# Rebalancing the pipelined four-layer GNN kernel: work moved between Scalar, Vector and Pool engines, stage lags and orders changed, the bf16 edge copy removed

A Trainium2 kernel in raw Bass, reviewed for correctness before it was run.

## The reference

~~~python
import numpy as np
import jax
import jax.numpy as jnp
def _softmax(x, axis=-1):
    return jax.nn.softmax(x, axis=axis)
def _gelu(x):
    return jax.nn.gelu(x, approximate=True)
def _silu(x):
    return jax.nn.silu(x)
def _sigmoid(x):
    return jax.nn.sigmoid(x)
def _layernorm(x, axis=-1, eps=1e-05):
    m = jnp.mean(x, axis=axis, keepdims=True)
    v = jnp.var(x, axis=axis, keepdims=True)
    return (x - m) / jnp.sqrt(v + eps)
def _scatter_add(tgt, idx, src, axis=0):
    return tgt.at[idx].add(src)
def _segment_sum(src, seg, n):
    return jax.ops.segment_sum(src, seg, n)
kernel_name = 'mk_adj_preln_d4_adj_r2_8bc050'
def setup_inputs(seed: int=0):
    np.random.seed(seed)
    _w = jnp.asarray
    def _rec_inputs():
        import jax
        import jax.numpy as jnp
        _gk = jax.random.key(seed)
        x = -0.0002928 + 1 * jax.random.normal(jax.random.fold_in(_gk, 1), (32, 256, 128), jnp.float32)
        _w = (1.0 + jnp.arange(256, dtype=jnp.float32)) ** (-0.5)
        _w = _w / _w.mean()
        _pij = jnp.clip(0.03125 * _w[:, None] * _w[None, :], 0.0, 1.0)
        _a = jax.random.uniform(jax.random.fold_in(_gk, 2), (32, 256, 256)) < _pij
        adj = _a.astype(jnp.int32)
        return (x, adj)
    x, adj = _rec_inputs()
    def _L0_gnn_setup():
        import jax, jax.numpy as jnp
        import numpy as np
        ALPHA = 0.2
        NEG_BIG = -9000000000000000.0
        key = jax.random.key(seed)
        k1, k2, k3, k4 = jax.random.split(key, 4)
        B, N, Fin, Fout = (8, 1024, 128, 128)
        h = jax.random.normal(k1, (B, N, Fin), dtype=jnp.float32)
        adj = jax.random.randint(k2, (B, N, N), 0, 2, dtype=jnp.int32)
        W = jax.random.normal(k3, (Fin, Fout), dtype=jnp.float32) * 0.05
        a = jax.random.normal(k4, (2 * Fout, 1), dtype=jnp.float32) * 0.05
        return {'h': h, 'adj': adj, 'W': W, 'a': a}
    _L0_gnn_all = _L0_gnn_setup()
    _L0_gnn_in = {k: v for k, v in _L0_gnn_all.items() if k in ('W', 'a')}
    del _L0_gnn_all
    def _L1_gnn_setup():
        import jax, jax.numpy as jnp
        import numpy as np
        NEG_INF = -9000000000000000.0
        LEAKY_SLOPE = 0.2
        key = jax.random.key(seed)
        k1, k2, k3, k4, k5, k6 = jax.random.split(key, 6)
        B, N, D = (256, 200, 128)
        hidden = jax.random.normal(k1, (B, N, D), dtype=jnp.float32)
        adj = jax.random.randint(k2, (B, N, N), 0, 5, dtype=jnp.int32)
        a0 = jax.random.normal(k3, (D,), dtype=jnp.float32)
        a1 = jax.random.normal(k4, (D,), dtype=jnp.float32)
        a2 = jax.random.normal(k5, (D,), dtype=jnp.float32)
        a3 = jax.random.normal(k6, (D,), dtype=jnp.float32)
        return {'hidden': hidden, 'adj': adj, 'a0': a0, 'a1': a1, 'a2': a2, 'a3': a3}
    _L1_gnn_all = _L1_gnn_setup()
    _L1_gnn_in = {k: v for k, v in _L1_gnn_all.items() if k in ('a0', 'a1', 'a2', 'a3')}
    del _L1_gnn_all
    def _L2_gnn_setup():
        import jax, jax.numpy as jnp
        import numpy as np
        B, N, D_IN, D_OUT, R = (8, 1024, 128, 128, 4)
        key = jax.random.key(seed)
        k1, k2, k3, k4 = jax.random.split(key, 4)
        x = jax.random.normal(k1, (B, N, D_IN), dtype=jnp.float32)
        adj = jnp.zeros((1,), dtype=jnp.float32)
        relation = jax.random.randint(k2, (B, N, N), 0, R + 1, dtype=jnp.int32)
        weight = jax.random.normal(k3, (R, D_IN, D_OUT), dtype=jnp.float32) * 0.05
        bias = jax.random.normal(k4, (D_OUT,), dtype=jnp.float32) * 0.05
        return {'x': x, 'adj': adj, 'relation': relation, 'weight': weight, 'bias': bias}
    _L2_gnn_all = _L2_gnn_setup()
    _L2_gnn_in = {k: v for k, v in _L2_gnn_all.items() if k in ('adj', 'weight', 'bias')}
    del _L2_gnn_all
    def _L3_gnn_setup():
        import jax, jax.numpy as jnp
        import numpy as np
        ALPHA = 0.2
        NEG_BIG = -9000000000000000.0
        key = jax.random.key(seed)
        k1, k2, k3, k4 = jax.random.split(key, 4)
        B, N, Fin, Fout = (16, 512, 128, 128)
        h = jax.random.normal(k1, (B, N, Fin), dtype=jnp.float32)
        adj = jax.random.randint(k2, (B, N, N), 0, 2, dtype=jnp.int32)
        def xavier(k, shape, gain=1.414):
            fan_in, fan_out = (shape[0], shape[1])
            bound = gain * np.sqrt(6.0 / (fan_in + fan_out))
            return jax.random.uniform(k, shape, jnp.float32, -bound, bound)
        W = xavier(k3, (Fin, Fout))
        a = xavier(k4, (2 * Fout, 1))
        return {'h': h, 'adj': adj, 'W': W, 'a': a}
    _L3_gnn_all = _L3_gnn_setup()
    _L3_gnn_in = {k: v for k, v in _L3_gnn_all.items() if k in ('W', 'a')}
    del _L3_gnn_all
    return {'x': x, 'adj': adj, 'L0_gnn_W': _L0_gnn_in['W'], 'L0_gnn_a': _L0_gnn_in['a'], 'L1_gnn_a0': _L1_gnn_in['a0'], 'L1_gnn_a1': _L1_gnn_in['a1'], 'L1_gnn_a2': _L1_gnn_in['a2'], 'L1_gnn_a3': _L1_gnn_in['a3'], 'L2_gnn_adj': _L2_gnn_in['adj'], 'L2_gnn_weight': _L2_gnn_in['weight'], 'L2_gnn_bias': _L2_gnn_in['bias'], 'L3_gnn_W': _L3_gnn_in['W'], 'L3_gnn_a': _L3_gnn_in['a']}
def reference(x, adj, L0_gnn_W, L0_gnn_a, L1_gnn_a0, L1_gnn_a1, L1_gnn_a2, L1_gnn_a3, L2_gnn_adj, L2_gnn_weight, L2_gnn_bias, L3_gnn_W, L3_gnn_a):
    import jax
    import jax.numpy as jnp
    def _L0_gnn_ref(h, adj, W, a):
        import jax, jax.numpy as jnp
        import numpy as np
        ALPHA = 0.2
        NEG_BIG = -9000000000000000.0
        Wh = jnp.einsum('bni,io->bno', h, W)
        Fout = W.shape[1]
        a1 = a[:Fout, 0]
        a2 = a[Fout:, 0]
        s1 = Wh @ a1
        s2 = Wh @ a2
        e = s1[:, :, None] + s2[:, None, :]
        e = jnp.where(e > 0, e, ALPHA * e)
        e = jnp.where(adj > 0, e, NEG_BIG)
        attention = jax.nn.softmax(e, axis=-1)
        h_prime = jnp.einsum('bij,bjo->bio', attention, Wh)
        return h_prime
    def _L1_gnn_ref(hidden, adj, a0, a1, a2, a3):
        import jax, jax.numpy as jnp
        import numpy as np
        NEG_INF = -9000000000000000.0
        LEAKY_SLOPE = 0.2
        def edge_score(a):
            s = jnp.einsum('bid,bjd->bij', hidden * a, hidden)
            return jax.nn.leaky_relu(s, LEAKY_SLOPE)
        e0, e1, e2, e3 = (edge_score(a0), edge_score(a1), edge_score(a2), edge_score(a3))
        alpha = jnp.where(adj == 1, e0, NEG_INF)
        alpha = jnp.where(adj == 2, e1, alpha)
        alpha = jnp.where(adj == 3, e2, alpha)
        alpha = jnp.where(adj == 4, e3, alpha)
        alpha = jax.nn.softmax(alpha, axis=-1)
        return jnp.matmul(alpha, hidden)
    def _L2_gnn_ref(x, adj, relation, weight, bias):
        import jax, jax.numpy as jnp
        import numpy as np
        B, N, D_IN, D_OUT, R = (8, 1024, 128, 128, 4)
        rel_ids = jnp.arange(1, weight.shape[0] + 1, dtype=relation.dtype)
        masks = (relation[None] == rel_ids[:, None, None, None]).astype(x.dtype)
        h = jnp.einsum('rbnm,bmd->rbnd', masks, x)
        y = jnp.einsum('rbnd,rdo->bno', h, weight)
        return y + bias
    def _L3_gnn_ref(h, adj, W, a):
        import jax, jax.numpy as jnp
        import numpy as np
        ALPHA = 0.2
        NEG_BIG = -9000000000000000.0
        Fout = W.shape[1]
        Wh = jnp.einsum('bnf,fo->bno', h, W)
        a1, a2 = (a[:Fout, 0], a[Fout:, 0])
        f1 = Wh @ a1
        f2 = Wh @ a2
        e = jax.nn.leaky_relu(f1[:, :, None] + f2[:, None, :], negative_slope=ALPHA)
        attention = jnp.where(adj > 0, e, jnp.float32(NEG_BIG))
        attention = jax.nn.softmax(attention, axis=2)
        h_prime = jnp.einsum('bij,bjo->bio', attention, Wh)
        return jax.nn.elu(h_prime)
    h = jnp.maximum(_layernorm(x, axis=-1), 0.0)
    x = x + _L0_gnn_ref(h, adj, L0_gnn_W, L0_gnn_a)
    h = jnp.maximum(_layernorm(x, axis=-1), 0.0)
    x = x + _L1_gnn_ref(h, adj, L1_gnn_a0, L1_gnn_a1, L1_gnn_a2, L1_gnn_a3)
    h = jnp.maximum(_layernorm(x, axis=-1), 0.0)
    x = x + _L2_gnn_ref(h, L2_gnn_adj, adj, L2_gnn_weight, L2_gnn_bias)
    h = jnp.maximum(_layernorm(x, axis=-1), 0.0)
    x = x + _L3_gnn_ref(h, adj, L3_gnn_W, L3_gnn_a)
    return x
_drawn_inputs = setup_inputs
def setup_inputs(seed=0):
    import zlib
    import numpy as np
    out = dict(_drawn_inputs(seed))
    spreads = {}
    factors = {'L0_gnn_a': 3.266, 'L2_gnn_bias': 3.512}
    for name, (base, spread) in spreads.items():
        noise = np.random.default_rng([zlib.crc32(name.encode()), seed]).standard_normal(out[name].shape)
        drawn = base * np.exp(spread * noise) if base else spread * noise
        out[name] = jnp.asarray(drawn.astype(out[name].dtype))
    for name, factor in factors.items():
        out[name] = (out[name] * factor).astype(out[name].dtype)
    return out
~~~

## The kernel before

This version passed the check below.

Parts that the change does not touch are left out, as marked.

~~~python
import numpy as np
import concourse.bass as bass
from concourse import mybir
from contextlib import ExitStack
B, N, D = 32, 256, 128
P = 128
T = N // P
R = 4
EPS = 1e-5
SLOPE = 0.2
BIG = 2.0 ** 53
SLOTS = 8
ROUNDS = B // SLOTS
STEPS_A_ROUND = 4 * SLOTS
ALL, ATTEND, GATS, MULTI_REL, RGCN_REL = (0, 1, 2, 3), (0, 1, 3), (0, 3), (1,), (2,)
NOT_LAST, NOT_MULTI, FIRST, LAST = (0, 1, 2), (0, 2, 3), (0,), (3,)
LAG_MAX = 7
PEELED = LAG_MAX + 2
def nth(rnd, layers, layer, k):
    return rnd * (len(layers) * SLOTS) + (layers.index(layer) * SLOTS + k + 1)
def opening(rnd, layer, k, banks):
    return isinstance(rnd, int) and rnd == 0 and layer == 0 and k < banks
def pipeline(eng, stages):
    def step(s, rnd, before):
        for stage, lag, layers in stages:
            i, r = (s - lag, rnd) if s >= lag else (s - lag + STEPS_A_ROUND, before)
            layer, k = divmod(i, SLOTS)
            if r is not None and layer in layers:
                stage(r, layer, k)
    for s in range(PEELED):
# ... lines 31 to 40 left out
GAT = ["stats", "aggr", "eps", "rstd", "norm", "xT", "hT", "wh", "v", "z", "relu", "e", "exp",
       "pT", "pTs", "pv", "rinv", "res"]
MULTI = (["stats", "aggr", "eps", "rstd", "norm", "h", "xT", "hT", "fill"]
         + [s + str(r) for r in range(R) for s in ("haT", "s", "pick")]
         + ["relu", "e", "exp", "pT", "pTs", "pv", "rinv", "res"])
RGCN = (["stats", "aggr", "eps", "rstd", "norm", "h"]
        + [s + str(r) for r in range(R) for s in ("m", "mh", "mhT")] + ["y", "xb", "res"])
STEPS = (["none", "rel", "relT", "masks"] + ["0" + s for s in GAT] + ["1" + s for s in MULTI]
         + ["2" + s for s in RGCN] + ["3" + s for s in GAT]
         + ["3ye", "3m", "3w", "3out"])
AT = {s: i + 1 for i, s in enumerate(STEPS)}
def gat_stack(nc, x, adj, w0, a0, m0, m1, m2, m3, w2, b2, w3, a3, out):
    f32, bf16, i32 = mybir.dt.float32, mybir.dt.bfloat16, mybir.dt.int32
    ALU = mybir.AluOpType
    ACT = mybir.ActivationFunctionType
# ... lines 56 to 59 left out
    with ctx:
        def sb(name, shape, dt=f32):
            return ctx.enter_context(nc.sbuf_tensor(name, shape, dt))
        def sem(name):
            return ctx.enter_context(nc.semaphore(name))
        ident = sb("ident", [P, P])
        ident_bf = sb("ident_bf", [P, P], bf16)
        negdiag = sb("negdiag", [P, P], bf16)
        w_gat = [sb("w_gat0", [P, D + 2]), sb("w_gat3", [P, D + 2])]
# ... lines 69 to 72 left out
        w_rel = sb("w_rel", [P, R, D])
        bias = sb("bias", [P, D])
        minus_half = sb("minus_half", [P, T])
        eps = sb("eps", [P, T])
        bias_t = sb("bias_t", [P, T, D])
        ones = sb("ones", [P, 1])
        xin = sb("xin", [P, SLOTS, T, D])
        x1 = sb("x1", [P, SLOTS, T, D])
        edges = sb("edges", [P, SLOTS, T, N], i32)
        absent = sb("absent", [P, SLOTS, T, N])
        edges_bf = sb("edges_bf", [P, SLOTS, T, N], bf16)
        h = sb("h", [P, SLOTS, T, D])
        xb = sb("xb", [P, SLOTS, T, D])
        result = sb("result", [P, SLOTS, T, D])
        st = sb("st", [P, SLOTS, T, 6])
        mv = sb("mv", [P, SLOTS, T, 2])
        ve = sb("ve", [P, SLOTS, T])
        rs = sb("rs", [P, SLOTS, T])
        nb = sb("nb", [P, SLOTS, T])
        neg_max = sb("neg_max", [P, SLOTS, T])
        total = sb("total", [P, SLOTS, T])
        rinv = sb("rinv", [P, SLOTS, T])
        hT = sb("hT", [P, 2, N])
        haT = sb("haT", [P, 2, N])
        val = sb("val", [P, 4, T, D + 2])
        edgesT = sb("edgesT", [P, 2, T, N])
        upper = sb("upper", [P, 2, T, N])
        neg_s = sb("neg_s", [P, 2, T, N])
        prob = sb("prob", [P, 2, T, N])
        pT = sb("pT", [P, 2, T, N])
        mhT = sb("mhT", [P, 4, N])
        expy = sb("expy", [P, 2, T, D])
        other = sb("other", [P, T * N], i32)
        other_f = sb("other_f", [P, T * N])
# ... lines 107 to 138 left out
        bank = [ctx.enter_context(nc.psum_tensor(f"bank{i}", [P, 512], f32)) for i in range(8)]
        ps_x = bank[0][:, 0:N]
        ps_v = bank[1][:, 0:T * (D + 2)].rearrange("p (t c) -> p t c", t=T)
        ps_z = bank[2][:, :].rearrange("p (t n) -> p t n", t=T)
        ps_p = bank[3][:, :].rearrange("p (t n) -> p t n", t=T)
        ps_o = bank[4][:, 0:T * D].rearrange("p (t d) -> p t d", t=T)
        ps_w = bank[6][:, :]
        ps_rel = bank[5][:, 0:N].bitcast(bf16).rearrange("p (t n) -> p t n", t=T)
        def bank_x(k):
            return bank[0][:, 0:N]
        def bank_v(k):
            return bank[1][:, 0:T * (D + 2)].rearrange("p (t c) -> p t c", t=T)
        def bank_edgesT(k):
            return bank[1][:, 0:N].bitcast(bf16).rearrange("p (t n) -> p t n", t=T)
        def bank_z(k):
            return bank[2 + k % 2][:, :].rearrange("p (t n) -> p t n", t=T)
        def bank_p(k):
            return bank[4 + k % 2][:, :].rearrange("p (t n) -> p t n", t=T)
        def bank_o(k):
            return bank[6 + k % 2][:, 0:T * D].rearrange("p (t d) -> p t d", t=T)
        x_loaded = [sem(f"x_loaded{k}") for k in range(SLOTS)]
        edges_loaded = [sem(f"edges_loaded{k}") for k in range(SLOTS)]
        stored = [sem(f"stored{k}") for k in range(SLOTS)]
        absent_ready = sem("absent_ready")
        edges_bf_ready = sem("edges_bf_ready")
        edges_checked = sem("edges_checked")
        stats_ready = sem("stats_ready")
        mv_ready = sem("mv_ready")
        ve_ready = sem("ve_ready")
        rs_ready = sem("rs_ready")
        nb_ready = sem("nb_ready")
        h_ready = sem("h_ready")
        hT_put = sem("hT_put")
        hT_ready = sem("hT_ready")
        haT_ready = sem("haT_ready")
        v_put = sem("v_put")
        v_ready = sem("v_ready")
        z_put = sem("z_put")
        r_ready = sem("r_ready")
        rm_ready = sem("rm_ready")
        z_taken = sem("z_taken")
        p_ready = sem("p_ready")
        pT_put = sem("pT_put")
        pT_ready = sem("pT_ready")
        o_put = sem("o_put")
        rinv_ready = sem("rinv_ready")
        expy_ready = sem("expy_ready")
        expm_ready = sem("expm_ready")
# ... lines 187 to 204 left out
        G = len(STEPS)
        CONSTS = 16 * 16
        block = ctx.enter_context(nc.Block())
        @block.sync
        def _(sp):
            for k in range(SLOTS):
                sp.dma_start(xin[:, k].rearrange("p t d -> p (t d)"), x_v[k]).then_inc(x_loaded[k], 16)
                sp.dma_start(edges[:, k].rearrange("p t n -> p (t n)"), adj_v[k]).then_inc(edges_loaded[k], 16)
                if k == 0:
                    sp.dma_start(bias_t[:, 0, :], b2.rearrange("(o d) -> o d", o=1).to_broadcast([P, D])).then_inc(loaded, 16)
# ... lines 215 to 220 left out
            for r in range(R):
                sp.dma_start(w_rel[:, r, :], w2[r, :, :]).then_inc(loaded, 16)
            sp.dma_start(bias[:, :], b2.rearrange("(o d) -> o d", o=1).to_broadcast([P, D])).then_inc(loaded, 16)
            def load(rnd, k):
                g = bass.ds(rnd * SLOTS + k, 1)
                sp.dma_start(xin[:, k].rearrange("p t d -> p (t d)"),
                             x_v[g].rearrange("o p n -> (o p) n")).then_inc(x_loaded[k], 16)
                sp.dma_start(edges[:, k].rearrange("p t n -> p (t n)"),
                             adj_v[g].rearrange("o p n -> (o p) n")).then_inc(edges_loaded[k], 16)
            def store(rnd, k):
                sp.wait_ge(result_ready, nth(rnd, LAST, 3, k))
                sp.sem_inc(sp_passed, 1)
                sp.dma_start(out_v[bass.ds(rnd * SLOTS + k, 1)].rearrange("o p n -> (o p) n"),
                             result[:, k].rearrange("p t d -> p (t d)")).then_inc(stored[k], 16)
            for k in range(SLOTS):
                sp.sem_inc(stored[k], 16)
            with sp.Fori(0, ROUNDS - 1) as rnd:
                for k in range(SLOTS):
                    sp.wait_ge(o_taken, nth(rnd, ALL, 0, k))
                    sp.sem_inc(sp_passed, 1)
                    sp.wait_ge(edges_bf_ready, nth(rnd, FIRST, 0, k))
                    sp.wait_ge(edges_checked, nth(rnd, FIRST, 0, k))
                    sp.sem_inc(sp_passed, 1)
                    load(rnd + 1, k)
                for k in range(SLOTS):
                    store(rnd, k)
            for k in range(SLOTS):
                store(ROUNDS - 1, k)
            for k in range(SLOTS):
                sp.wait_ge(stored[k], 16 * (ROUNDS + 1))
            sp.wait_ge(flag_ready, 1)
            with sp.If(sp.value_load(flag[0:1, 0:1], min_val=0, max_val=P) > 0):
                sp.sem_inc(g_step, 1)
                sp.sem_inc(g_stored, 16)
                with sp.Fori(0, B) as g:
                    sp.wait_ge(g_step, g * G + 1)
# ... lines 257 to 262 left out
        def _(pool):
            pool.memset(ident[:, :], 0.0).then_inc(ident_ready, 1)
            pool.memset(ident_bf[:, :], 0.0).then_inc(ident_ready, 1)
            pool.memset(negdiag[:, :], 0.0).then_inc(ident_ready, 1)
            pool.wait_ge(ident_ready, 3)
            for m, value in ((ident, 1.0), (ident_bf, 1.0), (negdiag, -BIG)):
                pool.affine_select(out=m[:, :], in_=m[:, :], compare_op=ALU.not_equal, fill=value, base=0,
                                   pattern=[[-1, P]], channel_multiplier=1).then_inc(ident_ready, 1)
# ... lines 271 to 273 left out
            pool.wait_ge(ident_ready, 9)
            def inverse_deviation(rnd, layer, k):
                pool.wait_ge(mv_ready, nth(rnd, ALL, layer, k))
                pool.tensor_tensor(ve[:, k], mv[:, k, :, 1], eps[:, :], ALU.add).then_inc(ve_ready, 1)
                pool.wait_ge(ve_ready, nth(rnd, ALL, layer, k))
                pool.tensor_tensor(rs[:, k], ve[:, k], minus_half[:, :], ALU.pow).then_inc(rs_ready, 1)
            def drown_absent(rnd, layer, k):
                pool.wait_ge(absent_ready, nth(rnd, FIRST, 0, k))
                pool.wait_ge(r_ready, nth(rnd, ATTEND, layer, k))
                pool.tensor_tensor(upper[:, k % 2], upper[:, k % 2], absent[:, k], ALU.add).then_inc(rm_ready, 1)
            def edges_to_bf16(rnd, layer, k):
                pool.wait_ge(edges_loaded[k], rnd * 16 + 16)
                if not (isinstance(rnd, int) and rnd == 0):
                    pool.wait_ge(v_put, nth(rnd - 1, NOT_MULTI, 2, k))
                pool.sem_inc(pool_passed, 1)
                for t in range(T):
                    last = pool.tensor_copy(edges_bf[:, k, t].rearrange("p (u q) -> p u q", u=T),
                                            edges[:, k, t].rearrange("p (q u) -> p u q", u=T))
                last.then_inc(edges_bf_ready, 1)
            def add_bias(rnd, layer, k):
                pool.wait_ge(o_taken, nth(rnd, ALL, 1, k))
                pool.tensor_tensor(xb[:, k], x1[:, k], bias_t[:, :, :], ALU.add).then_inc(xb_ready, 1)
            pool.wait_ge(loaded, CONSTS)
            pool.tensor_copy(bias_t[:, 1, :], bias_t[:, 0, :]).then_inc(pool_consts, 1)
            pool.wait_ge(pool_consts, 1)
            pipeline(pool, [(inverse_deviation, 1, ALL), (drown_absent, 3, ATTEND),
                            (edges_to_bf16, 1, FIRST), (add_bias, 2, RGCN_REL)])
            pool.wait_ge(flag_ready, 1)
            with pool.If(pool.value_load(flag[0:1, 0:1], min_val=0, max_val=P) > 0):
                with pool.Fori(0, B) as g:
                    for layer in range(4):
                        pool.wait_ge(g_step, g * G + AT[f"{layer}eps"])
                        pool.sem_inc(pool_passed, 1)
                        pool.tensor_scalar(gve[:, :], gmv[:, :, 1], EPS, None, ALU.add).then_inc(g_step, 1)
                        pool.wait_ge(g_step, g * G + AT[f"{layer}rstd"])
                        pool.tensor_tensor(grs[:, :], gve[:, :], minus_half[:, :], ALU.pow).then_inc(g_step, 1)
        @block.scalar
        def _(act):
            def turn(g, name):
                act.wait_ge(g_step, g * G + AT[name])
            def softmax_steps(g, layer, s1):
                turn(g, f"{layer}relu")
                for t in range(T):
                    src = ps_z[:, t, :] if s1 else gz[:, t, :]
                    last = act.activation(gr[:, t, :], src, ACT.Relu,
                                          bias=gv[:, t, D:D + 1] if s1 else 0.0, scale=(1 - SLOPE) / SLOPE)
                last.then_inc(g_step, 1)
                turn(g, f"{layer}exp")
                for t in range(T):
                    last = act.activation(gp[:, t, :], ge[:, t, :], ACT.Exp, bias=gnm[:, t:t + 1], scale=-1.0,
                                          accum_out=gsum[:, t:t + 1])
                last.then_inc(g_step, 1)
                turn(g, f"{layer}pTs")
                act.activation(gpT[:, :, :], ps_p, ACT.Copy).then_inc(g_step, 1)
            act.wait_ge(wT_done, 2)
            for i in range(2):
                last = act.activation(w_gatT[i][:, :], ps_w[:, i * D:(i + 1) * D], ACT.Copy)
            last.then_inc(wT_ready, 1)
            def normalize(rnd, layer, k):
                act.wait_ge(nb_ready, nth(rnd, ALL, layer, k))
                src = xin if layer == 0 else x1
                for t in range(T):
                    last = act.activation(h[:, k, t], src[:, k, t], ACT.Relu, bias=nb[:, k, t:t + 1],
                                          scale=rs[:, k, t:t + 1])
                last.then_inc(h_ready, 1)
            def take_hT(rnd, layer, k):
                act.wait_ge(hT_put, nth(rnd, ATTEND, layer, k))
                act.activation(hT[:, k % 2], bank_x(k), ACT.Copy).then_inc(hT_ready, 1)
            def take_v(rnd, layer, k):
                act.wait_ge(v_put, nth(rnd, NOT_MULTI, layer, k))
                if layer == 2:
                    act.activation(edgesT[:, k % 2], bank_edgesT(k), ACT.Copy).then_inc(v_ready, 1)
                else:
                    act.activation(val[:, k % 4], bank_v(k), ACT.Copy).then_inc(v_ready, 1)
            def upper_part(rnd, layer, k):
                act.wait_ge(z_put, nth(rnd, ALL, layer, k))
                if layer == 1:
                    act.activation(upper[:, k % 2], bank_z(k), ACT.Relu, scale=(1 - SLOPE) / SLOPE).then_inc(r_ready, 1)
                else:
                    for t in range(T):
                        last = act.activation(upper[:, k % 2, t], bank_z(k)[:, 0], ACT.Relu,
                                              bias=val[:, k % 4, t, D:D + 1], scale=(1 - SLOPE) / SLOPE)
                    last.then_inc(r_ready, 1)
            def exponentials(rnd, layer, k):
                act.wait_ge(z_taken, nth(rnd, ALL, layer, k))
                for t in range(T):
                    last = act.activation(prob[:, k % 2, t], neg_s[:, k % 2, t], ACT.Exp, bias=neg_max[:, k, t:t + 1],
                                          scale=-1.0, accum_out=total[:, k, t:t + 1])
                last.then_inc(p_ready, 1)
            def take_pT(rnd, layer, k):
                act.wait_ge(pT_put, nth(rnd, ATTEND, layer, k))
                act.activation(pT[:, k % 2], bank_p(k), ACT.Copy).then_inc(pT_ready, 1)
            def elu_exponential(rnd, layer, k):
                act.wait_ge(o_put, nth(rnd, ALL, layer, k))
                act.wait_ge(rinv_ready, nth(rnd, ATTEND, layer, k))
                for t in range(T):
                    last = act.activation(expy[:, k % 2, t], bank_o(k)[:, t], ACT.Exp, scale=rinv[:, k, t:t + 1])
                last.then_inc(expy_ready, 1)
            pipeline(act, [(take_pT, 5, ATTEND), (upper_part, 3, ATTEND), (take_hT, 2, ATTEND),
                           (exponentials, 4, ATTEND), (elu_exponential, 6, LAST), (take_v, 2, NOT_MULTI),
                           (normalize, 1, ALL)])
            act.wait_ge(flag_ready, 1)
            with act.If(act.value_load(flag[0:1, 0:1], min_val=0, max_val=P) > 0):
                with act.Fori(0, B) as g:
                    for layer in range(4):
                        if layer in (0, 3):
                            turn(g, f"{layer}hT")
                            act.activation(ghT[:, :], ps_x, ACT.Relu).then_inc(g_step, 1)
                            turn(g, f"{layer}v")
                            act.activation(gv[:, :, :], ps_v, ACT.Copy).then_inc(g_step, 1)
                            softmax_steps(g, layer, True)
                        elif layer == 1:
                            turn(g, "1hT")
                            act.activation(ghT[:, :], ps_x, ACT.Relu).then_inc(g_step, 1)
                            softmax_steps(g, layer, False)
                        else:
                            for r in range(R):
                                turn(g, f"2mhT{r}")
                                act.activation(gmhT[:, r, :], ps_z[:, 0, :], ACT.Copy).then_inc(g_step, 1)
                    turn(g, "3ye")
                    act.activation(gE[:, :, :], gy[:, :, :], ACT.Exp).then_inc(g_step, 1)
        @block.vector
        def _(dve):
# ... lines 397 to 399 left out
            for i in range(2):
                dve.tensor_scalar(w_gat[i][:, D:D + 1], ps_w[:, 256 + 2 * i:257 + 2 * i], 1 - SLOPE, None, ALU.mult)
                dve.tensor_scalar(w_gat[i][:, D + 1:D + 2], ps_w[:, 257 + 2 * i:258 + 2 * i], SLOPE, None, ALU.mult)
            dve.wait_ge(loaded, CONSTS)
            dve.tensor_scalar(a_rel_s[:, :], a_rel[:, :], SLOPE, None, ALU.mult).then_inc(constants, 1)
            dve.wait_ge(constants, 1)
            def softmax_steps(g, layer, z):
                turn(g, f"{layer}e")
                dve.sem_inc(dve_passed, 1)
                for t in range(T):
                    last = dve.tensor_tensor_reduce(out=ge[:, t, :], in0=z[:, t, :], in1=gr[:, t, :],
                                                    scale=-1.0, scalar=3.0e38, op0=ALU.add, op1=ALU.min,
                                                    accum_out=gnm[:, t:t + 1])
                last.then_inc(g_step, 1)
                turn(g, f"{layer}rinv")
                dve.reciprocal(grinv[:, :], gsum[:, :]).then_inc(g_step, 1)
            def statistics(rnd, layer, k):
                if layer == 0:
                    dve.wait_ge(x_loaded[k], rnd * 16 + 16)
                else:
                    dve.wait_ge(o_taken, nth(rnd, ALL, layer - 1, k))
                src = xin if layer == 0 else x1
                for t in range(T):
                    last = dve.bn_stats(st[:, k, t], src[:, k, t])
                last.then_inc(stats_ready, 1)
                dve.wait_ge(stats_ready, nth(rnd, ALL, layer, k))
                dve.sem_inc(dve_passed, 1)
                for t in range(T):
                    last = dve.bn_aggr(mv[:, k, t], st[:, k, t])
                last.then_inc(mv_ready, 1)
            def minus_mean(rnd, layer, k):
                dve.wait_ge(rs_ready, nth(rnd, ALL, layer, k))
                dve.scalar_tensor_tensor(nb[:, k], mv[:, k, :, 0], -1.0, rs[:, k], ALU.mult,
                                         ALU.mult).then_inc(nb_ready, 1)
            def mask_edges(rnd, layer, k):
                dve.wait_ge(edges_loaded[k], rnd * 16 + 16)
                if not (isinstance(rnd, int) and rnd == 0):
                    dve.wait_ge(rm_ready, nth(rnd - 1, ATTEND, 3, k))
                for t in range(T):
                    last = dve.tensor_scalar(absent[:, k, t].rearrange("p (u q) -> p u q", u=T),
                                             edges[:, k, t].rearrange("p (q u) -> p u q", u=T),
                                             0.0, -BIG, ALU.is_le, ALU.mult)
                last.then_inc(absent_ready, 1)
                if not (isinstance(rnd, int) and rnd == 0 and k == 0):
                    dve.wait_ge(edges_checked, nth(rnd, FIRST, 0, k) - 1)
                dve.scalar_tensor_tensor(other[:, :], edges[:, k].rearrange("p t n -> p (t n)"), -2, other[:, :],
                                         ALU.bitwise_and, ALU.bitwise_or).then_inc(edges_checked, 1)
            def scale_hT(rnd, layer, k):
                dve.wait_ge(hT_ready, nth(rnd, ATTEND, layer, k))
                dve.tensor_scalar(haT[:, k % 2], hT[:, k % 2], a_rel_s[:, 0:1], None, ALU.mult).then_inc(haT_ready, 1)
            def take_z(rnd, layer, k):
                if layer == 2:
                    dve.wait_ge(z_put, nth(rnd, ALL, layer, k))
                    dve.tensor_copy(mhT[:, k % 4], bank_z(k)[:, 0]).then_inc(z_taken, 1)
                    return
                dve.wait_ge(rm_ready, nth(rnd, ATTEND, layer, k))
                dve.sem_inc(dve_passed, 1)
                for t in range(T):
                    last = dve.tensor_tensor_reduce(
                        out=neg_s[:, k % 2, t], in0=bank_z(k)[:, t if layer == 1 else 0], in1=upper[:, k % 2, t],
                        scale=-1.0, scalar=3.0e38, op0=ALU.add, op1=ALU.min, accum_out=neg_max[:, k, t:t + 1])
                last.then_inc(z_taken, 1)
            def residual(rnd, layer, k):
                if layer == 2:
                    dve.wait_ge(xb_ready, nth(rnd, RGCN_REL, 2, k))
                    dve.wait_ge(o_put, nth(rnd, ALL, layer, k))
                    dve.tensor_tensor(x1[:, k], bank_o(k), xb[:, k], ALU.add).then_inc(o_taken, 1)
                    return
                dve.wait_ge(p_ready, nth(rnd, ATTEND, layer, k))
                dve.reciprocal(rinv[:, k], total[:, k]).then_inc(rinv_ready, 1)
                if layer == 3:
                    return
                dve.wait_ge(rinv_ready, nth(rnd, ATTEND, layer, k))
                dve.wait_ge(o_put, nth(rnd, ALL, layer, k))
                src = xin if layer == 0 else x1
                for t in range(T):
                    last = dve.scalar_tensor_tensor(x1[:, k, t], bank_o(k)[:, t], rinv[:, k, t:t + 1],
                                                    src[:, k, t], ALU.mult, ALU.add)
                last.then_inc(o_taken, 1)
            def elu(rnd, layer, k):
                dve.wait_ge(expy_ready, nth(rnd, LAST, 3, k))
                dve.tensor_scalar(expy[:, k % 2], expy[:, k % 2], 1.0, -1.0, ALU.min, ALU.add).then_inc(expm_ready, 1)
                dve.wait_ge(expm_ready, nth(rnd, LAST, 3, k))
                for t in range(T):
                    last = dve.scalar_tensor_tensor(expy[:, k % 2, t], bank_o(k)[:, t], rinv[:, k, t:t + 1],
                                                    expy[:, k % 2, t], ALU.mult, ALU.max)
                last.then_inc(o_taken, 1)
                dve.wait_ge(o_taken, nth(rnd, ALL, 3, k))
                dve.wait_ge(stored[k], rnd * 16 + 16)
                dve.tensor_tensor(result[:, k], expy[:, k % 2], x1[:, k], ALU.add).then_inc(result_ready, 1)
            dve.memset(other[:, :], 0).then_inc(flag_step, 1)
            dve.wait_ge(flag_step, 1)
            pipeline(dve, [(take_z, 4, ALL), (residual, 6, ALL), (scale_hT, 2, MULTI_REL), (minus_mean, 1, ALL),
                           (elu, 6, LAST), (mask_edges, 1, FIRST), (statistics, 0, ALL)])
            dve.wait_ge(edges_checked, B)
            dve.tensor_scalar(other_f[:, :], other[:, :], 0.0, None, ALU.not_equal).then_inc(flag_step, 1)
            dve.wait_ge(flag_step, 2)
            dve.reduce_max(other_row[:, :], other_f[:, :], mybir.AxisListType.X).then_inc(flag_step, 1)
            dve.wait_ge(flag_step, 4)
            dve.tensor_copy(flag[:, :], bank[0][0:1, 0:1]).then_inc(flag_ready, 1)
            dve.wait_ge(flag_ready, 1)
            with dve.If(dve.value_load(flag[0:1, 0:1], min_val=0, max_val=P) > 0):
                with dve.Fori(0, B) as g:
                    dve.wait_ge(g_loaded, 32 * g + 32)
                    adj_t = gadj[:, :, :].rearrange("p t (q u) -> p t u q", u=T)
                    def cols(a, t):
                        return a[:, t, :].rearrange("p (u q) -> p u q", u=T)
                    for t in range(T):
                        last = dve.tensor_scalar(cols(gnone, t), adj_t[:, t], 0.0, None, ALU.is_le)
# ... lines 509 to 517 left out
                    for layer in range(4):
# ... lines 519 to 535 left out
                        if layer == 1:
                            turn(g, "1fill")
                            dve.memset(gz[:, :, :], -BIG).then_inc(g_step, 1)
                            for r in range(R):
                                turn(g, f"1haT{r}")
                                dve.tensor_scalar(ghaT[:, :], ghT[:, :], a_rel_s[:, r:r + 1], None,
                                                  ALU.mult).then_inc(g_step, 1)
                                turn(g, f"1pick{r}")
                                dve.sem_inc(dve_passed, 1)
                                dve.copy_predicated(gz[:, :, :], gis[:, r], ps_z).then_inc(g_step, 1)
                        if layer == 2:
# ... lines 547 to 554 left out
                            turn(g, "2res")
                            dve.tensor_tensor(gx[:, :, :], ps_o, gxb[:, :, :], ALU.add).then_inc(g_step, 1)
                        else:
                            softmax_steps(g, layer, gz if layer == 1 else ps_z)
# ... lines 559 to 569 left out
                    turn(g, "3m")
                    dve.tensor_scalar(gE[:, :, :], gE[:, :, :], 1.0, -1.0, ALU.min, ALU.add).then_inc(g_step, 1)
                    turn(g, "3w")
                    dve.tensor_tensor(gw[:, :, :], gE[:, :, :], gy[:, :, :], ALU.max).then_inc(g_step, 1)
                    turn(g, "3out")
                    dve.wait_ge(g_stored, 16 * g + 16)
                    dve.tensor_tensor(gout[:, :, :], gw[:, :, :], gx[:, :, :], ALU.add).then_inc(g_step, 1)
        @block.tensor
        def _(pe):
# ... lines 579 to 582 left out
            for i in range(2):
                pe.transpose(ps_w[:, i * D:(i + 1) * D], w_gat[i][:, 0:D], ident[:, :]).then_inc(wT_done, 1)
            pe.wait_ge(wT_ready, 1)
            for i in range(2):
                pe.matmul(ps_w[:, 256 + 2 * i:258 + 2 * i], w_gatT[i][:, :], a_gat[i][:, :],
                          start=True, stop=True).then_inc(wa_done, 1)
            pe.wait_ge(constants, 1)
            def put_hT(rnd, layer, k):
                if not opening(rnd, layer, k, 1):
                    pe.wait_ge(hT_ready, nth(rnd, ATTEND, layer, k) - 1)
                pe.wait_ge(h_ready, nth(rnd, ALL, layer, k))
                for t in range(T):
                    last = pe.transpose(bank_x(k)[:, t * P:(t + 1) * P], h[:, k, t], ident[:, :])
                last.then_inc(hT_put, 1)
            def put_v(rnd, layer, k):
                if not opening(rnd, layer, k, 1):
                    pe.wait_ge(v_ready, nth(rnd, NOT_MULTI, layer, k) - 1)
                if layer == 2:
                    pe.wait_ge(edges_bf_ready, nth(rnd, FIRST, 0, k))
                    for t in range(T):
                        for u in range(T):
                            last = pe.transpose(bank_edgesT(k)[:, u, t * P:(t + 1) * P],
                                                edges_bf[:, k, t, u * P:(u + 1) * P], ident_bf[:, :])
                else:
                    pe.wait_ge(hT_ready, nth(rnd, ATTEND, layer, k))
                    for t in range(T):
                        last = pe.matmul(bank_v(k)[:, t], hT[:, k % 2, t * P:(t + 1) * P], w_gat[layer // 3][:, :],
                                         start=True, stop=True)
                last.then_inc(v_put, 1)
            def put_z(rnd, layer, k):
                if not opening(rnd, layer, k, 2):
                    pe.wait_ge(z_taken, nth(rnd, ALL, layer, k) - 2)
                z = bank_z(k)
                if layer == 1:
                    pe.wait_ge(haT_ready, nth(rnd, MULTI_REL, 1, k))
                    for t in range(T):
                        last = pe.matmul(z[:, t], haT[:, k % 2, t * P:(t + 1) * P], hT[:, k % 2], start=True, stop=True)
                elif layer == 2:
                    pe.wait_ge(h_ready, nth(rnd, ALL, layer, k))
                    pe.wait_ge(v_ready, nth(rnd, NOT_MULTI, layer, k))
                    for u in range(T):
                        last = pe.matmul(z[:, 0], h[:, k, u], edgesT[:, k % 2, u], start=(u == 0), stop=(u == T - 1))
                else:
                    pe.wait_ge(v_ready, nth(rnd, NOT_MULTI, layer, k))
                    for u in range(T):
                        last = pe.transpose(z[:, 0, u * P:(u + 1) * P],
                                            val[:, k % 4, u, D + 1:D + 2].to_broadcast([P, P]), ident[:, :])
                last.then_inc(z_put, 1)
            def put_pT(rnd, layer, k):
                if not opening(rnd, layer, k, 2):
                    pe.wait_ge(pT_ready, nth(rnd, ATTEND, layer, k) - 2)
                pe.wait_ge(p_ready, nth(rnd, ATTEND, layer, k))
                for t in range(T):
                    for u in range(T):
                        last = pe.transpose(bank_p(k)[:, u, t * P:(t + 1) * P], prob[:, k % 2, t, u * P:(u + 1) * P],
                                            ident[:, :])
                last.then_inc(pT_put, 1)
            def put_o(rnd, layer, k):
                if not opening(rnd, layer, k, 2):
                    pe.wait_ge(o_taken, nth(rnd, ALL, layer, k) - 2)
                if layer == 2:
                    pe.wait_ge(z_taken, nth(rnd, ALL, layer, k))
                    for t in range(T):
                        last = pe.matmul(bank_o(k)[:, t], mhT[:, k % 4, t * P:(t + 1) * P], w_rel[:, 0],
                                         start=True, stop=True)
                else:
                    pe.wait_ge(pT_ready, nth(rnd, ATTEND, layer, k))
                    values = h[:, k] if layer == 1 else val[:, k % 4, :, 0:D]
                    for t in range(T):
                        for u in range(T):
                            last = pe.matmul(bank_o(k)[:, t], pT[:, k % 2, u, t * P:(t + 1) * P], values[:, u],
                                             start=(u == 0), stop=(u == T - 1))
                last.then_inc(o_put, 1)
            pipeline(pe, [(put_z, 3, ALL), (put_hT, 2, ATTEND), (put_o, 5, ALL), (put_v, 2, NOT_MULTI),
                          (put_pT, 4, ATTEND)])
            pe.wait_ge(flag_step, 3)
            pe.matmul(bank[0][0:1, 0:1], other_row[:, :], ones[:, :], start=True, stop=True).then_inc(flag_step, 1)
            def attend(g, layer, v):
                turn(g, f"{layer}pT")
                for t in range(T):
                    for u in range(T):
                        last = pe.transpose(ps_p[:, u, t * P:(t + 1) * P], gp[:, t, u * P:(u + 1) * P], ident[:, :])
                last.then_inc(g_step, 1)
                turn(g, f"{layer}pv")
# ... lines 667 to 671 left out
            def transpose_x(g, layer):
                turn(g, f"{layer}xT")
                for t in range(T):
                    last = pe.transpose(ps_x[:, t * P:(t + 1) * P], gxn[:, t, :], ident[:, :])
                last.then_inc(g_step, 1)
            pe.wait_ge(flag_ready, 1)
# ... lines 678 to 725 left out
_INS = ["x", "adj", "L0_gnn_W", "L0_gnn_a", "L1_gnn_a0", "L1_gnn_a1", "L1_gnn_a2", "L1_gnn_a3",
        "L2_gnn_weight", "L2_gnn_bias", "L3_gnn_W", "L3_gnn_a"]
def kernel(**inputs):
# ... lines 729 to 732 left out
    for name in _INS:
        a = np.ascontiguousarray(inputs[name])
        arrays[f"in_{name}"] = a
        args.append(nc.dram_tensor(f"in_{name}", a.shape, mybir.dt.from_np(a.dtype), kind="ExternalInput").ap())
    args.append(nc.dram_tensor("out_x", (B, N, D), mybir.dt.float32, kind="ExternalOutput").ap())
# ... lines 738 to 741 left out
~~~

## The change

The change evens out the engines of the software pipeline. Centring for the two GAT layers moves to the Vector engine with the ReLU folded into the PSUM evacuation, some evacuations move from Scalar to Vector, and the final residual add moves to Pool. The bf16 copy of the edges is dropped: layer 2 transposes the fp32 `absent` mask and recovers 0/1 edges with a scaled, biased Copy. Long stages are split and the lags lengthened, up to 8, so that engines wait less on each other.

~~~diff
--- before.py
+++ after.py
@@ -13,9 +13,9 @@
 ROUNDS = B // SLOTS
 STEPS_A_ROUND = 4 * SLOTS
 ALL, ATTEND, GATS, MULTI_REL, RGCN_REL = (0, 1, 2, 3), (0, 1, 3), (0, 3), (1,), (2,)
 NOT_LAST, NOT_MULTI, FIRST, LAST = (0, 1, 2), (0, 2, 3), (0,), (3,)
-LAG_MAX = 7
+LAG_MAX = 8
 PEELED = LAG_MAX + 2
 def nth(rnd, layers, layer, k):
     return rnd * (len(layers) * SLOTS) + (layers.index(layer) * SLOTS + k + 1)
 def opening(rnd, layer, k, banks):
@@ -79,9 +79,8 @@
         xin = sb("xin", [P, SLOTS, T, D])
         x1 = sb("x1", [P, SLOTS, T, D])
         edges = sb("edges", [P, SLOTS, T, N], i32)
         absent = sb("absent", [P, SLOTS, T, N])
-        edges_bf = sb("edges_bf", [P, SLOTS, T, N], bf16)
         h = sb("h", [P, SLOTS, T, D])
         xb = sb("xb", [P, SLOTS, T, D])
         result = sb("result", [P, SLOTS, T, D])
         st = sb("st", [P, SLOTS, T, 6])
@@ -148,9 +147,9 @@
             return bank[0][:, 0:N]
         def bank_v(k):
             return bank[1][:, 0:T * (D + 2)].rearrange("p (t c) -> p t c", t=T)
         def bank_edgesT(k):
-            return bank[1][:, 0:N].bitcast(bf16).rearrange("p (t n) -> p t n", t=T)
+            return bank[1][:, :].rearrange("p (t n) -> p t n", t=T)
         def bank_z(k):
             return bank[2 + k % 2][:, :].rearrange("p (t n) -> p t n", t=T)
         def bank_p(k):
             return bank[4 + k % 2][:, :].rearrange("p (t n) -> p t n", t=T)
@@ -159,9 +158,8 @@
         x_loaded = [sem(f"x_loaded{k}") for k in range(SLOTS)]
         edges_loaded = [sem(f"edges_loaded{k}") for k in range(SLOTS)]
         stored = [sem(f"stored{k}") for k in range(SLOTS)]
         absent_ready = sem("absent_ready")
-        edges_bf_ready = sem("edges_bf_ready")
         edges_checked = sem("edges_checked")
         stats_ready = sem("stats_ready")
         mv_ready = sem("mv_ready")
         ve_ready = sem("ve_ready")
@@ -237,10 +235,9 @@
             with sp.Fori(0, ROUNDS - 1) as rnd:
                 for k in range(SLOTS):
                     sp.wait_ge(o_taken, nth(rnd, ALL, 0, k))
                     sp.sem_inc(sp_passed, 1)
-                    sp.wait_ge(edges_bf_ready, nth(rnd, FIRST, 0, k))
-                    sp.wait_ge(edges_checked, nth(rnd, FIRST, 0, k))
+                    sp.wait_ge(edges_checked, nth(rnd, RGCN_REL, 2, k))
                     sp.sem_inc(sp_passed, 1)
                     load(rnd + 1, k)
                 for k in range(SLOTS):
                     store(rnd, k)
@@ -280,25 +277,19 @@
             def drown_absent(rnd, layer, k):
                 pool.wait_ge(absent_ready, nth(rnd, FIRST, 0, k))
                 pool.wait_ge(r_ready, nth(rnd, ATTEND, layer, k))
                 pool.tensor_tensor(upper[:, k % 2], upper[:, k % 2], absent[:, k], ALU.add).then_inc(rm_ready, 1)
-            def edges_to_bf16(rnd, layer, k):
-                pool.wait_ge(edges_loaded[k], rnd * 16 + 16)
-                if not (isinstance(rnd, int) and rnd == 0):
-                    pool.wait_ge(v_put, nth(rnd - 1, NOT_MULTI, 2, k))
-                pool.sem_inc(pool_passed, 1)
-                for t in range(T):
-                    last = pool.tensor_copy(edges_bf[:, k, t].rearrange("p (u q) -> p u q", u=T),
-                                            edges[:, k, t].rearrange("p (q u) -> p u q", u=T))
-                last.then_inc(edges_bf_ready, 1)
             def add_bias(rnd, layer, k):
                 pool.wait_ge(o_taken, nth(rnd, ALL, 1, k))
                 pool.tensor_tensor(xb[:, k], x1[:, k], bias_t[:, :, :], ALU.add).then_inc(xb_ready, 1)
             pool.wait_ge(loaded, CONSTS)
             pool.tensor_copy(bias_t[:, 1, :], bias_t[:, 0, :]).then_inc(pool_consts, 1)
             pool.wait_ge(pool_consts, 1)
-            pipeline(pool, [(inverse_deviation, 1, ALL), (drown_absent, 3, ATTEND),
-                            (edges_to_bf16, 1, FIRST), (add_bias, 2, RGCN_REL)])
+            def add_x(rnd, layer, k):
+                pool.wait_ge(o_taken, nth(rnd, ALL, 3, k))
+                pool.tensor_tensor(result[:, k], result[:, k], x1[:, k], ALU.add).then_inc(result_ready, 1)
+            pipeline(pool, [(inverse_deviation, 1, ALL), (drown_absent, 4, ATTEND), (add_x, 8, LAST),
+                            (add_bias, 2, RGCN_REL)])
             pool.wait_ge(flag_ready, 1)
             with pool.If(pool.value_load(flag[0:1, 0:1], min_val=0, max_val=P) > 0):
                 with pool.Fori(0, B) as g:
                     for layer in range(4):
@@ -329,21 +320,21 @@
             for i in range(2):
                 last = act.activation(w_gatT[i][:, :], ps_w[:, i * D:(i + 1) * D], ACT.Copy)
             last.then_inc(wT_ready, 1)
             def normalize(rnd, layer, k):
-                act.wait_ge(nb_ready, nth(rnd, ALL, layer, k))
-                src = xin if layer == 0 else x1
-                for t in range(T):
-                    last = act.activation(h[:, k, t], src[:, k, t], ACT.Relu, bias=nb[:, k, t:t + 1],
+                act.wait_ge(nb_ready, nth(rnd, (1, 2), layer, k))
+                for t in range(T):
+                    last = act.activation(h[:, k, t], x1[:, k, t], ACT.Relu, bias=nb[:, k, t:t + 1],
                                           scale=rs[:, k, t:t + 1])
                 last.then_inc(h_ready, 1)
             def take_hT(rnd, layer, k):
                 act.wait_ge(hT_put, nth(rnd, ATTEND, layer, k))
-                act.activation(hT[:, k % 2], bank_x(k), ACT.Copy).then_inc(hT_ready, 1)
+                act.activation(hT[:, k % 2], bank_x(k), ACT.Relu).then_inc(hT_ready, 1)
             def take_v(rnd, layer, k):
                 act.wait_ge(v_put, nth(rnd, NOT_MULTI, layer, k))
                 if layer == 2:
-                    act.activation(edgesT[:, k % 2], bank_edgesT(k), ACT.Copy).then_inc(v_ready, 1)
+                    act.activation(edgesT[:, k % 2], bank_edgesT(k), ACT.Copy, bias=1.0,
+                                   scale=1.0 / BIG).then_inc(v_ready, 1)
                 else:
                     act.activation(val[:, k % 4], bank_v(k), ACT.Copy).then_inc(v_ready, 1)
             def upper_part(rnd, layer, k):
                 act.wait_ge(z_put, nth(rnd, ALL, layer, k))
@@ -368,11 +359,11 @@
                 act.wait_ge(rinv_ready, nth(rnd, ATTEND, layer, k))
                 for t in range(T):
                     last = act.activation(expy[:, k % 2, t], bank_o(k)[:, t], ACT.Exp, scale=rinv[:, k, t:t + 1])
                 last.then_inc(expy_ready, 1)
-            pipeline(act, [(take_pT, 5, ATTEND), (upper_part, 3, ATTEND), (take_hT, 2, ATTEND),
-                           (exponentials, 4, ATTEND), (elu_exponential, 6, LAST), (take_v, 2, NOT_MULTI),
-                           (normalize, 1, ALL)])
+            pipeline(act, [(elu_exponential, 7, LAST), (take_pT, 6, ATTEND), (upper_part, 4, ATTEND),
+                           (normalize, 2, (1, 2)), (exponentials, 5, ATTEND), (take_hT, 2, (0, 3)),
+                           (take_v, 3, (0, 2))])
             act.wait_ge(flag_ready, 1)
             with act.If(act.value_load(flag[0:1, 0:1], min_val=0, max_val=P) > 0):
                 with act.Fori(0, B) as g:
                     for layer in range(4):
@@ -421,13 +412,27 @@
                 src = xin if layer == 0 else x1
                 for t in range(T):
                     last = dve.bn_stats(st[:, k, t], src[:, k, t])
                 last.then_inc(stats_ready, 1)
+            def mean_and_variance(rnd, layer, k):
                 dve.wait_ge(stats_ready, nth(rnd, ALL, layer, k))
                 dve.sem_inc(dve_passed, 1)
                 for t in range(T):
                     last = dve.bn_aggr(mv[:, k, t], st[:, k, t])
                 last.then_inc(mv_ready, 1)
+            def center(rnd, layer, k):
+                dve.wait_ge(rs_ready, nth(rnd, ALL, layer, k))
+                src = xin if layer == 0 else x1
+                for t in range(T):
+                    last = dve.tensor_scalar(h[:, k, t], src[:, k, t], mv[:, k, t, 0:1], rs[:, k, t:t + 1],
+                                             ALU.subtract, ALU.mult)
+                last.then_inc(h_ready, 1)
+            def take_hT(rnd, layer, k):
+                dve.wait_ge(hT_put, nth(rnd, ATTEND, layer, k))
+                dve.tensor_copy(hT[:, k % 2], bank_x(k)).then_inc(hT_ready, 1)
+            def take_v(rnd, layer, k):
+                dve.wait_ge(v_put, nth(rnd, NOT_MULTI, layer, k))
+                dve.tensor_copy(val[:, k % 4], bank_v(k)).then_inc(v_ready, 1)
             def minus_mean(rnd, layer, k):
                 dve.wait_ge(rs_ready, nth(rnd, ALL, layer, k))
                 dve.scalar_tensor_tensor(nb[:, k], mv[:, k, :, 0], -1.0, rs[:, k], ALU.mult,
                                          ALU.mult).then_inc(nb_ready, 1)
@@ -439,10 +444,11 @@
                     last = dve.tensor_scalar(absent[:, k, t].rearrange("p (u q) -> p u q", u=T),
                                              edges[:, k, t].rearrange("p (q u) -> p u q", u=T),
                                              0.0, -BIG, ALU.is_le, ALU.mult)
                 last.then_inc(absent_ready, 1)
+            def check_edges(rnd, layer, k):
                 if not (isinstance(rnd, int) and rnd == 0 and k == 0):
-                    dve.wait_ge(edges_checked, nth(rnd, FIRST, 0, k) - 1)
+                    dve.wait_ge(edges_checked, nth(rnd, RGCN_REL, 2, k) - 1)
                 dve.scalar_tensor_tensor(other[:, :], edges[:, k].rearrange("p t n -> p (t n)"), -2, other[:, :],
                                          ALU.bitwise_and, ALU.bitwise_or).then_inc(edges_checked, 1)
             def scale_hT(rnd, layer, k):
                 dve.wait_ge(hT_ready, nth(rnd, ATTEND, layer, k))
@@ -458,40 +464,41 @@
                     last = dve.tensor_tensor_reduce(
                         out=neg_s[:, k % 2, t], in0=bank_z(k)[:, t if layer == 1 else 0], in1=upper[:, k % 2, t],
                         scale=-1.0, scalar=3.0e38, op0=ALU.add, op1=ALU.min, accum_out=neg_max[:, k, t:t + 1])
                 last.then_inc(z_taken, 1)
+            def invert_sums(rnd, layer, k):
+                dve.wait_ge(p_ready, nth(rnd, ATTEND, layer, k))
+                dve.reciprocal(rinv[:, k], total[:, k]).then_inc(rinv_ready, 1)
             def residual(rnd, layer, k):
                 if layer == 2:
                     dve.wait_ge(xb_ready, nth(rnd, RGCN_REL, 2, k))
                     dve.wait_ge(o_put, nth(rnd, ALL, layer, k))
                     dve.tensor_tensor(x1[:, k], bank_o(k), xb[:, k], ALU.add).then_inc(o_taken, 1)
                     return
-                dve.wait_ge(p_ready, nth(rnd, ATTEND, layer, k))
-                dve.reciprocal(rinv[:, k], total[:, k]).then_inc(rinv_ready, 1)
-                if layer == 3:
-                    return
                 dve.wait_ge(rinv_ready, nth(rnd, ATTEND, layer, k))
                 dve.wait_ge(o_put, nth(rnd, ALL, layer, k))
                 src = xin if layer == 0 else x1
                 for t in range(T):
                     last = dve.scalar_tensor_tensor(x1[:, k, t], bank_o(k)[:, t], rinv[:, k, t:t + 1],
                                                     src[:, k, t], ALU.mult, ALU.add)
                 last.then_inc(o_taken, 1)
-            def elu(rnd, layer, k):
+            def elu_lower(rnd, layer, k):
                 dve.wait_ge(expy_ready, nth(rnd, LAST, 3, k))
                 dve.tensor_scalar(expy[:, k % 2], expy[:, k % 2], 1.0, -1.0, ALU.min, ALU.add).then_inc(expm_ready, 1)
+            def elu(rnd, layer, k):
                 dve.wait_ge(expm_ready, nth(rnd, LAST, 3, k))
-                for t in range(T):
-                    last = dve.scalar_tensor_tensor(expy[:, k % 2, t], bank_o(k)[:, t], rinv[:, k, t:t + 1],
+                dve.wait_ge(stored[k], rnd * 16 + 16)
+                for t in range(T):
+                    last = dve.scalar_tensor_tensor(result[:, k, t], bank_o(k)[:, t], rinv[:, k, t:t + 1],
                                                     expy[:, k % 2, t], ALU.mult, ALU.max)
                 last.then_inc(o_taken, 1)
-                dve.wait_ge(o_taken, nth(rnd, ALL, 3, k))
-                dve.wait_ge(stored[k], rnd * 16 + 16)
-                dve.tensor_tensor(result[:, k], expy[:, k % 2], x1[:, k], ALU.add).then_inc(result_ready, 1)
             dve.memset(other[:, :], 0).then_inc(flag_step, 1)
             dve.wait_ge(flag_step, 1)
-            pipeline(dve, [(take_z, 4, ALL), (residual, 6, ALL), (scale_hT, 2, MULTI_REL), (minus_mean, 1, ALL),
-                           (elu, 6, LAST), (mask_edges, 1, FIRST), (statistics, 0, ALL)])
+            pipeline(dve, [(residual, 7, NOT_LAST), (take_z, 5, ALL), (elu_lower, 7, LAST), (statistics, 0, ALL),
+                           (elu, 7, LAST), (invert_sums, 6, ATTEND), (mean_and_variance, 0, ALL),
+                           (take_hT, 2, MULTI_REL), (take_v, 3, LAST), (scale_hT, 3, MULTI_REL),
+                           (minus_mean, 1, (1, 2)), (mask_edges, 1, FIRST), (check_edges, 1, RGCN_REL),
+                           (center, 1, GATS)])
             dve.wait_ge(edges_checked, B)
             dve.tensor_scalar(other_f[:, :], other[:, :], 0.0, None, ALU.not_equal).then_inc(flag_step, 1)
             dve.wait_ge(flag_step, 2)
             dve.reduce_max(other_row[:, :], other_f[:, :], mybir.AxisListType.X).then_inc(flag_step, 1)
@@ -597,13 +604,13 @@
             def put_v(rnd, layer, k):
                 if not opening(rnd, layer, k, 1):
                     pe.wait_ge(v_ready, nth(rnd, NOT_MULTI, layer, k) - 1)
                 if layer == 2:
-                    pe.wait_ge(edges_bf_ready, nth(rnd, FIRST, 0, k))
+                    pe.wait_ge(absent_ready, nth(rnd, FIRST, 0, k))
                     for t in range(T):
                         for u in range(T):
                             last = pe.transpose(bank_edgesT(k)[:, u, t * P:(t + 1) * P],
-                                                edges_bf[:, k, t, u * P:(u + 1) * P], ident_bf[:, :])
+                                                absent[:, k, t, u * P:(u + 1) * P], ident[:, :])
                 else:
                     pe.wait_ge(hT_ready, nth(rnd, ATTEND, layer, k))
                     for t in range(T):
                         last = pe.matmul(bank_v(k)[:, t], hT[:, k % 2, t * P:(t + 1) * P], w_gat[layer // 3][:, :],
@@ -652,10 +659,10 @@
                         for u in range(T):
                             last = pe.matmul(bank_o(k)[:, t], pT[:, k % 2, u, t * P:(t + 1) * P], values[:, u],
                                              start=(u == 0), stop=(u == T - 1))
                 last.then_inc(o_put, 1)
-            pipeline(pe, [(put_z, 3, ALL), (put_hT, 2, ATTEND), (put_o, 5, ALL), (put_v, 2, NOT_MULTI),
-                          (put_pT, 4, ATTEND)])
+            pipeline(pe, [(put_z, 4, ALL), (put_pT, 6, ATTEND), (put_v, 3, NOT_MULTI), (put_hT, 2, ATTEND),
+                          (put_o, 6, ALL)])
             pe.wait_ge(flag_step, 3)
             pe.matmul(bank[0][0:1, 0:1], other_row[:, :], ones[:, :], start=True, stop=True).then_inc(flag_step, 1)
             def attend(g, layer, v):
                 turn(g, f"{layer}pT")
~~~

## The check

The check is the build for the chip, then a run in the instruction-level simulator with its race detector on. The run must end, and the outputs must be finite and agree with the reference within bounds. The ways it can end:

A. it passes
B. a data race: two accesses to the same memory (SBUF, PSUM or DRAM) that nothing orders, a PSUM bank conflict among them
C. a semaphore race: a wait that different increments can meet, or an increment or clear that is not ordered with a wait and can change what the wait sees
D. deadlock or hang: instructions wait on each other for ever, whether the build finds the cycle, the simulator stops, or the run times out
E. NaN or inf turns up in an output or on the way
F. wrong values: finite, but they differ from the reference by more than the check allows
G. a read of memory that was never written or still holds another tile's data, or an access out of bounds
H. the build refuses the kernel: no space, an operand or instruction that the hardware rules do not allow, or a check of the builder such as low-precision accumulation
I. the chip stops the program with an error

## The review, before the run

An item is I = 32·rnd + 8·layer + k, and a stage of lag L runs it at step I+L.

**`h_ready`, the least trusted place.** It now has two producers: Vector `center` (layers 0, 3; lag 1) and Scalar `normalize` (layers 1, 2; lag 2).
- From layer 0 to 1, `normalize(8)` waits on `nb_ready`, which `minus_mean(8)` raises after `center(7)`. This is ordered.
- From layer 2 to 3, `center(24)` runs at Vector step 25 and needs only Scalar step 23 (through `z_put(20)` and `o_put(18)`). It is unordered with `normalize(22)` and `normalize(23)`, so the increments do not form one chain.
- `put_z(22)` waits for 23 at PE step 26. At step 25 PE already waited for `v_ready(21)`, and Scalar runs `normalize(22)` before `take_v(21)`, so the 23 required increments are already in the past.
- `put_hT(24)` waits for 25 after `put_v(23)` waited for `v_ready(22)`, which follows `normalize(23)`. Only `center(24)` can supply the 25th.
- `put_z(23)` comes a step later still. Each wait therefore has one meaning, though a detector that demands totally ordered increments could object.

**`hT_ready`, `v_ready`.** Both also have two producers. `put_hT` and `put_v` wait for the previous take, and each take waits for its put, so the increments form a chain.

**Other counts.**
- `nb_ready` is 16 a round on both sides, with `(1, 2)`.
- `edges_checked` is 8 a round, 32 in all, which matches `B`.
- `check_edges` at rnd 0, k 0 falls inside the loop and waits for 0, which is harmless. `other` was already covered by `flag_step`.
- `result_ready` is now raised only by Pool, in order.

**Reused buffers.**
- `hT`, layer 1: `put_z(i)` reads at PE step i+4, ahead of `put_hT(i+2)` in the same step. `take_hT(i+2)` waits for that put. Safe.
- `haT`: rewritten only after `hT_ready(i+2)`. Safe.
- `val`: `put_o(i)` at PE step i+6 precedes `put_v(i+4)` at i+7. `upper_part(i)` is covered by `rm_ready` before the Vector `take_v`. Safe.
- `upper`: `put_z(i+2)` waits for `z_taken(i)`. Safe.
- `neg_s`, `prob`: covered by `p_ready` and `pT_put`. Safe.
- `expy` and the output bank: `put_o(i+2)` waits for `o_taken(i)`, raised by `elu`. `elu` follows `expm_ready`, so Scalar has left the bank.
- `mhT`, `pT`, `edgesT`: PE order before the next put protects each one.
- `absent`: `put_v` of layer 2 now reads it. `mask_edges` of the next round waits for `rm_ready` of layer 3, which follows `put_z(24+k)`, later on PE than `put_v(16+k)`. Safe.
- `edges`: SP waits for the layer 2 `edges_checked`, later on Vector than `mask_edges`. Safe.
- `xin`: `center` precedes the layer 0 `o_taken` on Vector. Safe.
- `x1`: Pool's `add_x(24+k)` reads it at step 32+k. `residual(32+k)` overwrites it only after `rm_ready(32+k)`, from Pool step 36+k. Safe.
- `result`: `elu` waits for `stored[k]`, `add_x` for `o_taken`, the store for `result_ready`. Safe.

**Same-engine reads after writes.** `bn_aggr` keeps its `stats_ready` wait, `scale_hT` waits for `hT_ready`, `residual` for `rinv_ready` and `elu` for `expm_ready`. `center` reads `mv` after the `mv_ready` to `rs_ready` round trip.

**Deadlock.** PE step s needs earlier steps of the other engines, plus Scalar's `take_pT(s-6)` and `normalize(s-2)`. Those need only PE's `put_z` and `put_pT`, which come earlier in that step. Vector's `take_z(s-5)` needs Pool step s-1. `PEELED` becomes 10, which covers the opening cases, and `LAG_MAX` 8 fits `add_x`. SP loads wait on check steps 17 to 24, well before the next round. No cycle found.

**Layouts and numerics.** `absent` uses the same column permutation as the removed copy. -2^53 · 2^-53 + 1 is exactly 0, and 0 + 1 is 1. The fp32 transposes fill all 512 columns of bank 1. ReLU after transposition equals ReLU before it, and GAT layers read `h` only through `hT`. Copy with an immediate bias fits the Trainium skill's ScalarE page, "ScalarE: Activation LUTs", which gives the instruction scale and bias and says constant adds run there. A small doubt remains about Copy's special handling.

Chances: A 0.57, B 0.05, C 0.21, D 0.04, E 0.01, F 0.05, G 0.01, H 0.05, I 0.01

Forecast: A

## The result

The version passed the check.

## Why

It holds because every moved stage kept a wait, or a place in an engine's order, that protects its data. The steps below follow `pipeline` (item i runs at step i + lag), whose body is partly left out. No single-change variant was run, so each "slip" is not run.

**`h_ready`, two producers.** `center` raises it for layers 0 and 3, `normalize` for layers 1 and 2.
- Items 0 to 8 are chained: `normalize` waits for `nb_ready`, and `minus_mean(8)` follows `center(7)` on Vector.
- At the layer 2 to 3 boundary, `center(24)` is unordered with `normalize(22)` and `normalize(23)`, so the 23rd increment may come from either engine.
- `put_z(22)` waits for 23 at PE step 26. One step earlier, `put_v(22)` ran `pe.wait_ge(v_ready, nth(rnd, NOT_MULTI, layer, k) - 1)`, which is `take_v(21)`. Scalar runs that after `normalize(22)`, because `(normalize, 2, (1, 2))` precedes `(take_v, 3, (0, 2))`.
- `put_hT(24)` follows `put_v(23)`, which proves `normalize(23)`. The count can then reach 25 only with `center(24)`.
- Slip: list `take_v` before `normalize`. The wait for 23 could then be met by `center(24)`, an ambiguous semaphore. The data of `put_z(22)` would still be held by its own `v_ready` wait.

**`hT`.** At lag 4, `put_z(i)` shares PE step i+4 with `put_hT(i+2)`, which leads to a rewrite of the same half of `hT`. `put_z` stands first in the PE list, and Vector's `take_hT` waits for `hT_put`. With the earlier lag of 3 they were a step apart. Slip: list `put_hT` first, and the kernel deadlocks: its layer 1 wait for `normalize(s-2)` would hold back `put_pT` and `put_z`, which Scalar needs before it reaches `normalize(s-2)`.

**`absent` in place of `edges_bf`.** `put_v` waits for `absent_ready`. The next round's `mask_edges` waits for `rm_ready` of layer 3, which follows `put_z(24+k)`, nine PE steps after `put_v(16+k)`. The mask holds 0 or -2^53, and `bias=1.0, scale=1.0 / BIG` maps these to exactly 1 and 0. Slip: drop the bias, and the adjacency becomes 0 and -1.

**`edges`.** `check_edges` moved to layer 2, and SP's wait moved with it to `nth(rnd, RGCN_REL, 2, k)`. The checks still number 8 a round, 32 in all, which meets `dve.wait_ge(edges_checked, B)`. `mask_edges` is earlier on Vector, so one wait covers both readers.

**`result` and `x1`.** `elu` waits for `stored[k]`, Pool's `add_x` waits for `o_taken`, and the store waits for `result_ready`. The next round's layer 0 `residual` writes `x1` after `take_z` has waited for `rm_ready(32+k)`. Pool raises that at step 36+k, after `add_x(24+k)` at step 32+k.

**Split stages.** `mean_and_variance` keeps its `stats_ready` wait and `elu` its `expm_ready` wait. `center` reads `mv` only after the round trip through Pool.

**Deadlock.** `put_hT` of layer 1 needs `normalize(s-2)` in the same step. Scalar reaches it after `take_pT` and `upper_part`, which need `put_pT` and `put_z`. Both precede `put_hT` in the PE list.

**Not settled.** The pass shows that neither the race detector nor the value check objected. It does not show speed, nor exercise by itself every allowed timing. The reference draws `adj` as 0 or 1, so `check_edges` gathers 0 and `flag` stays 0: on such inputs the slow branch is not taken, and the pass does not test it. The change leaves that branch's shown code alone.

## On a chip

The pass leaves open whether a chip's Copy ACTIVATE applies the immediate `bias=1.0` and `scale=1.0 / BIG` as the simulator did: the Trainium skill's page "ScalarE activation tables: per-element evaluation and per-set limits" says the compiler back end gives Copy operand handling of its own. Real engine timing and any gain in speed are also open; nothing shown covers a run on a chip.

## The review in hindsight

The forecast was right. The deciding step was to admit that the increments of `h_ready` "do not form one chain" and still trace each wait: "Scalar runs `normalize(22)` before `take_v(21)`, so the 23 required increments are already in the past." That turned a plausible semaphore race into an argument from list order.

The doubt about Copy's special handling was reasonable from the pages, and the pass closes it for the build and the simulator: without the scale and bias, layer 2 would have worked with 0 and -2^53.

One gap is real but harmless. The review did not check the operand form of the new `center`, which takes two pointer scalars in one instruction. Both `mv` and `rs` are declared with the default `f32`, so the same-dtype rule is met. The 0.21 on a semaphore race left room for a detector that demands totally ordered increments; the pass shows that this one did not object here.

## What to carry to other kernels

When a counting semaphore gains a second producing engine, go to each boundary between producers and ask, for every wait, which increments the waiter already knows to be past. Where the increments do not form one chain, look for an earlier wait on the same engine that proves the missing ones. When lags change, look for a reader and the step that leads to its buffer's rewrite now falling in the same step: there check whether the order of the stage list is part of what protects the data, as it is for `hT` here. When a reader moves later, move the wait of whoever refills its buffer too, unless a wait already there covers the later reader, and recount the total.
